# A change to a kernel

A Trainium2 kernel in raw Bass for eight cores. Each change is traced through the code before it is run; then its result is given, and at the end why.

## The inputs

From the reference program:

~~~python
kernel_name = 'mk_seq_preln_d1_jaxref_1024_941ef7'
def setup_inputs(seed: int = 0):
    np.random.seed(seed)
    _w = jnp.asarray
    def _L0_attn_setup():
        import jax, jax.numpy as jnp
        import numpy as np
        INF_APPROX = 1e+30
        ROTARY_BASE = 10000.0
        D_HEAD = 128
        def _rope(x, base=ROTARY_BASE):
            _, length, _, width = x.shape
            half = width // 2
            positions = jnp.arange(length, dtype=x.dtype)
            dims = jnp.arange(half, dtype=x.dtype)
            ang_freqs = jnp.power(base, -dims / half)
            radians = positions[:, None] * ang_freqs[None, :]
            cos = jnp.cos(radians)[None, :, None, :]
            sin = jnp.sin(radians)[None, :, None, :]
            even, odd = jnp.split(x, 2, axis=-1)
            return jnp.concatenate([even * cos - odd * sin, even * sin + odd * cos], axis=-1)
        key = jax.random.key(seed)
        k1, k2, k3, k4, k5 = jax.random.split(key, 5)
        B, T, M, H, D = (2, 4096, 1024, 8, 128)
        n_layer = 24
        x = jax.random.normal(k1, (B, T, M), dtype=jnp.float32)
        std_qkv = M ** (-0.5)
        std_o = (M * 2 * n_layer) ** (-0.5)
        w_aq = jnp.zeros((M, H, D), dtype=jnp.float32)
        w_ak = std_qkv * jax.random.normal(k3, (M, H, D), dtype=jnp.float32)
        w_av = std_qkv * jax.random.normal(k4, (M, H, D), dtype=jnp.float32)
        w_ao = std_o * jax.random.normal(k5, (H, D, M), dtype=jnp.float32)
        return {'x': x, 'w_aq': w_aq, 'w_ak': w_ak, 'w_av': w_av, 'w_ao': w_ao}
    _L0_attn_in = _L0_attn_setup()
    def _L0_ffn_setup():
        import jax, jax.numpy as jnp
        import numpy as np
        D, H, E, K, S = (1024, 2048, 8, 2, 1)
        B, L = (4, 2048)
        key = jax.random.key(seed)
        ks = jax.random.split(key, 9)
        std = 0.02
        return {'x': jax.random.normal(ks[0], (B, L, D), dtype=jnp.float32), 'router_w': jax.random.normal(ks[1], (E, D), dtype=jnp.float32) * std, 'experts_bias': jnp.zeros((E,), dtype=jnp.float32), 'w1': jax.random.normal(ks[2], (E, D, H), dtype=jnp.float32) * std, 'w3': jax.random.normal(ks[3], (E, D, H), dtype=jnp.float32) * std, 'w2': jax.random.normal(ks[4], (E, H, D), dtype=jnp.float32) * std, 'sw1': jax.random.normal(ks[5], (S, D, H), dtype=jnp.float32) * std, 'sw3': jax.random.normal(ks[6], (S, D, H), dtype=jnp.float32) * std, 'sw2': jax.random.normal(ks[7], (S, H, D), dtype=jnp.float32) * std}
    _L0_ffn_in = _L0_ffn_setup()
    _d = {
        "L0_attn_x": _L0_attn_in["x"],
        "L0_attn_w_aq": _L0_attn_in["w_aq"],
        "L0_attn_w_ak": _L0_attn_in["w_ak"],
        "L0_attn_w_av": _L0_attn_in["w_av"],
        "L0_attn_w_ao": _L0_attn_in["w_ao"],
        "L0_ffn_router_w": _L0_ffn_in["router_w"],
        "L0_ffn_experts_bias": _L0_ffn_in["experts_bias"],
        "L0_ffn_w1": _L0_ffn_in["w1"],
        "L0_ffn_w3": _L0_ffn_in["w3"],
        "L0_ffn_w2": _L0_ffn_in["w2"],
        "L0_ffn_sw1": _L0_ffn_in["sw1"],
        "L0_ffn_sw3": _L0_ffn_in["sw3"],
        "L0_ffn_sw2": _L0_ffn_in["sw2"],
    }
    _x0 = _d["L0_attn_x"]
    _d["L0_attn_x"] = jax.random.normal(jax.random.fold_in(jax.random.key(seed), 1), (8, 2048, 1024), dtype=_x0.dtype)
    del _x0
    return _d
~~~

## The kernel

This version passes the check below. Parts that the changes do not touch are left out, as marked.

~~~python
import numpy as np
import ml_dtypes
import concourse.bass as bass
import concourse.mybir as mybir
from concourse.bass_utils import run_bass_kernel_spmd
from contextlib import ExitStack
F32 = mybir.dt.float32
BF16 = mybir.dt.bfloat16
I32 = mybir.dt.int32
AF = mybir.ActivationFunctionType
ALU = mybir.AluOpType
AX = mybir.AxisListType
T = 2048
DM = 1024
NH = 8
DH = 128
NE = 8
HF = 2048
KC = DM // 128
NTT = T // 128
NB = 39
NSH = NTT
NBLK = NSH + NB
NEG = -1e30
EPS = 1e-5
VP = 130
XR = 10
SKIP = 8192
def host_consts():
# ... lines 30 to 34 left out
    sn = np.concatenate([np.sin(rad), np.sin(rad)], 0)
    csn = np.concatenate([cs, sn], 1).astype(np.float32)
    r = np.arange(128)
    ident = np.eye(128)
    tri = np.where(r[:, None] > r[None, :], NEG, 0.0)
    rot = np.zeros((128, 128))
    rot[r[:64], r[:64] + 64] = -1.0
    rot[r[:64] + 64, r[:64]] = 1.0
    before = np.where(r[:, None] < r[None, :], 1.0, 0.0)
    cb = np.concatenate([ident, tri, rot.T, before, np.ones((128, 128))], 1).astype(ml_dtypes.bfloat16)
    row = np.concatenate([8.0 - np.arange(8), 128.0 * np.arange(16), np.arange(NB)])
    cf = np.concatenate([np.tile(row, (128, 1)), np.arange(2)[None, :] * 128 + r[:, None],
                         np.arange(8)[None, :] * 128 + r[:, None], np.full((128, 1), -0.5),
                         np.full((128, 1), 0.5)], 1).astype(np.float32)
    ci = (np.arange(NTT)[None, :] * 128 + r[:, None]).astype(np.int32)
    tb0 = np.zeros((NB * 128, 2), dtype=np.int32)
    tb0[:, 0] = T + np.tile(r, NB)
    return {"c_csn": csn, "c_b": np.ascontiguousarray(cb), "c_f": np.ascontiguousarray(cf),
            "c_i": np.ascontiguousarray(ci), "c_tb": tb0,
            "c_zf": np.zeros((128, DM), dtype=np.float32),
            "c_zb": np.zeros((128, DM), dtype=ml_dtypes.bfloat16)}
NCF = 8 + 16 + NB + 2 + 8 + 2
def build_nc():
    nc = bass.Bass("TRN2", target_bir_lowering=False)
    def inp(name, shape, dt):
        return nc.dram_tensor(name, shape, dt, kind="ExternalInput").ap()
    x_d = inp("x", [T, DM], F32)
    wq_d = inp("wq", [128, 8192], F32)
    wk_d = inp("wk", [128, 8192], F32)
    wv_d = inp("wv", [128, 8192], F32)
    wo_d = inp("wo", [128, 8192], F32)
    rw_d = inp("rw", [128, 64], F32)
    eb_d = inp("eb", [NE], F32)
    w13_d = inp("w13", [(NE + 1) * 2 * 128, 16384], F32)
    w2_d = inp("w2", [(NE + 1) * 8 * 128, 2048], F32)
    csn_d = inp("c_csn", [128, 2 * T], F32)
    cb_d = inp("c_b", [128, 640], BF16)
    cf_d = inp("c_f", [128, NCF], F32)
    ci_d = inp("c_i", [128, NTT], I32)
    tb0_d = inp("c_tb", [NB * 128, 2], I32)
    zf_d = inp("c_zf", [128, DM], F32)
    zb_d = inp("c_zb", [128, DM], BF16)
    out_d = nc.dram_tensor("out", [T + 128, DM], F32, kind="ExternalOutput").ap()
    w13b_d = nc.dram_tensor("w13b", [(NE - 1) * 2 * 128, 16384], BF16).ap()
    xn2_d = nc.dram_tensor("xn2", [T + 128, DM], BF16).ap()
    tb_d = nc.dram_tensor("tb", [NB * 128, 2], I32).ap()
    def sb(name, n, dt=BF16):
        return nc.alloc_sbuf_tensor(name, [128, n], dt)
    w13 = sb("w13s", 32768)
    w2v = sb("w2v", NTT * NH * VP)
    ot = sb("ot", 8 * T)
    wvo = sb("wvo", 8192)
    al = sb("al", 21504)
    xr_t = sb("xr", 3 * DM, F32)
    xn_t = sb("xn", 2 * DM)
    cb = sb("cb", 640)
    cf = sb("cf", NCF, F32)
    rwT = sb("rwT", 64)
    bias_rep = sb("bias_rep", 8, F32)
    stat = sb("stat", 4 * 12, F32)
    mv = sb("mv", 4 * 2, F32)
    lnp = sb("lnp", 4 * 3, F32)
    mxs = sb("mxs", 8, F32)
    negm = sb("negm", 2, F32)
    rl = sb("rl", 8, F32)
    lg = sb("lg", 128, F32)
    ci = sb("ci", NTT, I32)
    wvo_f = wvo[:, :].bitcast(F32)
    wvo_i = wvo[:, :].bitcast(I32)
    r_c, r_oh1, r_oh2 = (wvo_f[:, i * 128:(i + 1) * 128] for i in range(3))
    r_m = wvo_f[:, 384:480]
    r_e = wvo_f[:, 480:512]
    r_b = wvo_f[:, 512:512 + NB * 3]
    r_sel = wvo[:, 1280:1408]
    slot_i = wvo_i[:, 704:736]
    pk = wvo_i[:, 736:800]
    idx13 = wvo_i[:, 800:800 + NB * 2]
    idx2 = wvo_i[:, 960:960 + NB * 8]
    tbl = wvo_i[:, 1280:1280 + NB * 2]
    identb, trimask, rotm = cb[:, 0:128], cb[:, 128:256], cb[:, 256:384]
    beforem, onesm = cb[:, 384:512], cb[:, 512:640]
    w8 = cf[:, 0:8]
    thr = cf[:, 8:24]
    iob = cf[:, 24:24 + NB]
    pcol13 = cf[:, 24 + NB:26 + NB]
    pcol2 = cf[:, 26 + NB:34 + NB]
    mhalf = cf[:, 34 + NB:35 + NB]
    phalf = cf[:, 35 + NB:36 + NB]
    wq_s = w13[:, 0:8192]
    wk_s = w13[:, 8192:16384]
    xnT = w13[:, 16384:32768]
    va = w2v[:, :].rearrange("p (t h c) -> p t h c", t=NTT, h=NH)
    w2_s = w2v[:, 0:16384]
    def qk_s(h, which):
        o = (h % 2) * 4096 + which * 2048
        return al[:, o:o + 2048]
    cs_s = al[:, 8192:10240]
    sn_s = al[:, 10240:12288]
    pt = [al[:, 12288 + i * 512:12288 + (i + 1) * 512] for i in range(4)]
    qb = [al[:, 14336 + i * 512:14336 + (i + 1) * 512] for i in range(2)]
    sq = [al[:, 15360 + i * 512:15360 + (i + 1) * 512] for i in range(2)]
    obf = [al[:, 16384 + i * 512:16384 + (i + 1) * 512] for i in range(2)]
    alf = al[:, :].bitcast(F32)
    t1a = [alf[:, 8704 + i * 512:8704 + (i + 1) * 512] for i in range(2)]
    t1b = [alf[:, 9728 + i * 512:9728 + (i + 1) * 512] for i in range(2)]
    xn2T = [al[:, i * 1024:(i + 1) * 1024] for i in range(XR)]
    eo = [al[:, 10240 + i * 512:10240 + (i + 1) * 512] for i in range(4)]
    eoT = [al[:, 12288 + i * 2048:12288 + (i + 1) * 2048] for i in range(2)]
    slu = [al[:, 16384 + i * 512:16384 + (i + 1) * 512] for i in range(2)]
    yt = [alf[:, 8704 + i * 1024:8704 + (i + 1) * 1024] for i in range(2)]
    xr = [xr_t[:, i * DM:(i + 1) * DM] for i in range(3)]
    xn = [xn_t[:, i * DM:(i + 1) * DM] for i in range(2)]
    otf = ot[:, :].bitcast(F32)
    xl = [otf[:, i * DM:(i + 1) * DM] for i in range(8)]
    def xs_of(g):
        return xl[g % 8] if g < NTT else xr[g % 3]
    xrb = xr_t[:, :].bitcast(BF16)
    xgT = [xrb[:, i * 1024:(i + 1) * 1024] for i in range(2)]
    yt3 = yt + [xr[2]]
    def yt_of(n):
        return yt[n % 2] if n < NSH else yt3[(n - NSH) % 3]
    def yt_free(n):
        return n - 1 if n < NSH + 2 else n - 2
    ps = [nc.alloc_psum_tensor(f"ps{i}", [128, 512], F32).ap() for i in range(8)]
    psb = [p[:, :].bitcast(BF16) for p in ps]
    stack = ExitStack()
    nc._ch_stack = stack
    def sem(name):
        return stack.enter_context(nc.semaphore(name))
    ld_c = sem("ld_c")
    ld_ci = sem("ld_ci")
    ld_xl = [sem(f"ld_xl{i}") for i in range(8)]
    ld_w = [sem(f"ld_w{i}") for i in range(3)]
    ld_wo = sem("ld_wo")
    ld_tab = sem("ld_tab")
    ld_x = [sem(f"ld_x{i}") for i in range(3)]
    init_d = sem("init_d")
    st_x2 = [sem(f"st_x2{i}") for i in range(3)]
    st_xn = [sem(f"st_xn{i}") for i in range(2)]
    precast = sem("precast")
    ls13 = [sem(f"ls13_{i}") for i in range(4)]
    ls2 = [sem(f"ls2_{i}") for i in range(8)]
    l13 = [sem(f"l13_{i}") for i in range(2)]
    st_w = [sem(f"st_w{i}") for i in range(2)]
    cp_w = sem("cp_w")
    l2 = [sem(f"l2_{i}") for i in range(8)]
    ld_xg = [sem(f"ld_xg{i}") for i in range(2)]
    acc_y = sem("acc_y")
    sc_tb = sem("sc_tb")
    ld_tb = sem("ld_tb")
    vone = sem("vone")
    ln_st = sem("ln_st")
    ln_ag = sem("ln_ag")
    ln_pl = sem("ln_pl")
    xn_act = sem("xn_act")
    ln_tp = sem("ln_tp")
    ln_te = sem("ln_te")
    v_pe = sem("v_pe")
    v_evd = sem("v_evd")
    v_eva = sem("v_eva")
    pj_pe = sem("pj_pe")
    rp_qb = sem("rp_qb")
    rp_rot = sem("rp_rot")
    rp_cos = sem("rp_cos")
    rp_sin = sem("rp_sin")
    rp_out = sem("rp_out")
    sq_pl = sem("sq_pl")
    nm_pe = sem("nm_pe")
    mx_dve = sem("mx_dve")
    ng_pl = sem("ng_pl")
    sc_pe = sem("sc_pe")
    ex_act = sem("ex_act")
    pv_pe = sem("pv_pe")
    rl_dve = sem("rl_dve")
    o_ev = sem("o_ev")
    ot_pe = sem("ot_pe")
    ot_ev = sem("ot_ev")
    wo_pe = sem("wo_pe")
    x2_dve = sem("x2_dve")
    lg_pe = sem("lg_pe")
    lg_ev = sem("lg_ev")
    rt = sem("rt")
    rt_act = sem("rt_act")
    rt_pe = sem("rt_pe")
    a_pe = sem("a_pe")
    si_act = sem("si_act")
    eo_dve = sem("eo_dve")
    tp_pe = sem("tp_pe")
    te_dve = sem("te_dve")
    w2f_pe = sem("w2f_pe")
    y_act = sem("y_act")
    y_dve = sem("y_dve")
    xt_pe = sem("xt_pe")
    xt_act = sem("xt_act")
    RT_SEL = 15
    RT_SLOT = 37
    RT_IDX = 54
    def steps(h):
        s = 0
        for qc in range(4):
            for kt in range(4 * qc + 4):
                yield s, qc, kt
                s += 1
    QSTART = (0, 4, 12, 24)
    def sp_prog(e):
        e.dma_start(out=cb[:, :], in_=cb_d).then_inc(ld_c, 16)
        e.dma_start(out=cf[:, :], in_=cf_d).then_inc(ld_c, 16)
        for tt in range(NTT):
            if tt >= 8:
                e.wait_ge(xn_act, tt - 7)
            e.dma_start(out=xl[tt % 8], in_=x_d[tt * 128:(tt + 1) * 128, :]).then_inc(ld_xl[tt % 8], 16)
        e.dma_start(out=ci[:, :], in_=ci_d).then_inc(ld_ci, 16)
        e.dma_start(out=bias_rep[:, :],
                    in_=eb_d.rearrange("(a b) -> a b", a=1).broadcast_to([128, 8])).then_inc(ld_ci, 16)
        for g in range(NTT, NTT + 3):
            e.dma_start(out=xr[g % 3], in_=x_d[(g - 16) * 128:(g - 15) * 128, :]).then_inc(ld_x[g % 3], 16)
        e.dma_start(out=tb_d, in_=tb0_d).then_inc(init_d, 16)
        e.dma_start(out=xn2_d[T:T + 128, :], in_=zb_d).then_inc(init_d, 16)
        e.dma_start(out=out_d[T:T + 128, :], in_=zf_d).then_inc(init_d, 16)
        for tt in range(NTT):
            g = NTT + tt
            e.wait_ge(x2_dve, 2 * tt + 2)
            e.dma_start(out=out_d[tt * 128:(tt + 1) * 128, :], in_=xr[g % 3]).then_inc(st_x2[g % 3], 16)
            e.wait_ge(xn_act, g + 1)
            e.dma_start(out=xn2_d[tt * 128:(tt + 1) * 128, :], in_=xn[tt % 2]).then_inc(st_xn[tt % 2], 16)
            if tt + 3 < NTT:
                e.wait_ge(st_x2[g % 3], 16 * (tt // 3 + 1))
                e.dma_start(out=xr[g % 3], in_=x_d[(tt + 3) * 128:(tt + 4) * 128, :]).then_inc(ld_x[g % 3], 16)
        e.wait_ge(sc_tb, 16 * 32)
        e.dma_start(out=tbl[:, :].rearrange("p (b c) -> p b c", c=2),
                    in_=tb_d.rearrange("(b p) c -> p b c", p=128)).then_inc(ld_tb, 16)
        for i in range(3):
            e.wait_ge(st_x2[i], 16 * len(range((i - 16) % 3, 16, 3)))
        e.wait_ge(init_d, 48)
        e.wait_ge(acc_y, 16 * NBLK)
    def pool_ln(e, g):
        p = lnp[:, (g % 4) * 3:(g % 4) * 3 + 3]
        m = mv[:, (g % 4) * 2:(g % 4) * 2 + 2]
        e.wait_ge(ln_ag, g + 1)
        if g >= 4:
            e.wait_ge(xn_act, g - 3)
        e.tensor_scalar_add(p[:, 0:1], m[:, 1:2], EPS).then_inc(ln_pl, 1)
        e.wait_ge(ln_pl, 3 * g + 1)
        e.tensor_tensor(p[:, 1:2], p[:, 0:1], mhalf, ALU.pow).then_inc(ln_pl, 1)
        e.wait_ge(ln_pl, 3 * g + 2)
        e.tensor_scalar(p[:, 2:3], m[:, 0:1], p[:, 1:2], -1.0, ALU.mult, ALU.mult).then_inc(ln_pl, 1)
    def pool_rope(e, r):
        h, which, ts = r // 8, (r % 8) // 4, r % 4
        dst = qk_s(h, which)[:, ts * 512:(ts + 1) * 512]
        e.wait_ge(rp_cos, r + 1)
        e.wait_ge(rp_sin, r + 1)
        e.tensor_add(dst, t1a[r % 2], t1b[r % 2]).then_inc(rp_out, 1)
        e.wait_ge(rp_out, r + 1)
        if r >= 2:
            e.wait_ge(nm_pe, r - 1)
        e.tensor_mul(sq[r % 2], dst, dst).then_inc(sq_pl, 1)
    def pool_bound(e, h):
        nm = negm[:, h % 2:h % 2 + 1]
        e.wait_ge(mx_dve, 2 * h + 2)
        if h >= 2:
            e.wait_ge(ex_act, 40 * (h - 1))
        e.tensor_mul(mxs[:, 2:3], mxs[:, 0:1], mxs[:, 1:2]).then_inc(ng_pl, 1)
        e.wait_ge(ng_pl, 4 * h + 1)
        e.tensor_scalar_add(mxs[:, 3:4], mxs[:, 2:3], 1e-30).then_inc(ng_pl, 1)
        e.wait_ge(ng_pl, 4 * h + 2)
        e.tensor_tensor(mxs[:, 4:5], mxs[:, 3:4], phalf, ALU.pow).then_inc(ng_pl, 1)
        e.wait_ge(ng_pl, 4 * h + 3)
        e.tensor_scalar_mul(nm, mxs[:, 4:5], -1.02 / DH).then_inc(ng_pl, 1)
    def pool_precast(e, i):
        e.dma_start(out=w13b_d[(i - 4) * 64:(i - 3) * 64, :], in_=w13_d[i * 64:(i + 1) * 64, :],
                    max_dma_last_dim=8192).then_inc(precast, 16)
    def pool_acc(e, lim, n):
        e.wait_ge(y_act, n + 1)
        e.wait_ge(y_dve, n + 1)
        if n > 0:
            e.wait_ge(acc_y, 16 * n)
        if n < NSH:
            g = NTT + n
            e.wait_ge(st_x2[g % 3], 16 * (n // 3 + 1))
            e.dma_start(out=out_d[n * 128:(n + 1) * 128, :], in_=yt_of(n),
                        accum_op=ALU.add).then_inc(acc_y, 16)
        else:
            b = n - NSH
            if b == 0:
                e.wait_ge(init_d, 48)
            e.indirect_dma_start(out=out_d, out_offset=bass.IndirectOffsetOnAxis(ap=tbl[:, 2 * b:2 * b + 1], axis=0),
                                 in_=yt_of(n), in_offset=None, bounds_check=lim, oob_is_err=True,
                                 compute_op=ALU.add).then_inc(acc_y, 16)
    def pool_g13(e, lim, b, k):
        if b < NE:
            e.wait_ge(precast, 16 * 4 * b)
        e.wait_ge(a_pe, 4 * (NSH + b - 1) + 2 * k + 2)
        e.indirect_dma_start(out=w13[:, k * 16384:(k + 1) * 16384], out_offset=None, in_=w13b_d[0:256 * min(b, NE - 1), :],
                             in_offset=bass.IndirectOffsetOnAxis(ap=idx13[:, 2 * b + k:2 * b + k + 1], axis=0),
                             bounds_check=lim, oob_is_err=False).then_inc(l13[k], 16)
    def pool_stage(e, c):
        e.wait_ge(wo_pe, 32)
        e.dma_start(out=ot[:, c * 8192:(c + 1) * 8192], in_=w13_d[0:128, c * 8192:(c + 1) * 8192],
                    max_dma_last_dim=8192).then_inc(st_w[c], 16)
    def pool_w2first(e, j):
        e.wait_ge(w2f_pe, 8 * (NSH - 1) + j + 1)
        e.dma_start(out=w2_s[:, j * 2048:(j + 1) * 2048],
                    in_=w2_d[j * 128:(j + 1) * 128, :]).then_inc(l2[j], 16)
    def pool_g2(e, lim, b, j):
        e.wait_ge(w2f_pe, 8 * (NSH + b - 1) + j + 1)
        e.indirect_dma_start(out=w2_s[:, j * 2048:(j + 1) * 2048], out_offset=None, in_=w2_d[0:NE * 1024, :],
                             in_offset=bass.IndirectOffsetOnAxis(ap=idx2[:, 8 * b + j:8 * b + j + 1], axis=0),
                             bounds_check=lim, oob_is_err=False).then_inc(l2[j], 16)
    def pool_xg(e, lim, b):
        if b >= 2:
            e.wait_ge(xt_pe, b - 1)
        e.indirect_dma_start(out=xn[b % 2], out_offset=None, in_=xn2_d,
                             in_offset=bass.IndirectOffsetOnAxis(ap=tbl[:, 2 * b:2 * b + 1], axis=0),
                             bounds_check=lim, oob_is_err=True).then_inc(ld_xg[b % 2], 16)
    def pool_prog(e):
        limt = e.to_reg(T + 127)
        lims = e.to_reg(NB * 128 - 1)
        lim13s = [e.to_reg(256 * x - 1) for x in range(1, NE)]
        lim2 = e.to_reg(NE * 1024 - 1)
        e.dma_start(out=wvo[:, :], in_=wv_d, max_dma_last_dim=8192).then_inc(ld_w[0], 16)
        e.dma_start(out=wq_s, in_=wq_d, max_dma_last_dim=8192).then_inc(ld_w[1], 16)
        e.dma_start(out=wk_s, in_=wk_d, max_dma_last_dim=8192).then_inc(ld_w[2], 16)
        e.dma_start(out=al[:, 8192:12288], in_=csn_d, max_dma_last_dim=8192).then_inc(ld_tab, 16)
        e.dma_start(out=rwT[:, :], in_=rw_d).then_inc(ld_tab, 16)
        e.memset(va[:, :, :, 128:129], 1.0).then_inc(vone, 1)
        e.wait_ge(ld_c, 32)
        npc = 4
        for g in range(NTT):
            pool_ln(e, g)
            if g in (7, 11, 15):
                pool_precast(e, npc)
                npc += 1
        for r in range(64):
            pool_rope(e, r)
            if r % 8 == 7:
                pool_bound(e, r // 8)
            if r % 5 == 4:
                pool_precast(e, npc)
                npc += 1
            if r == 7:
                e.wait_ge(v_pe, 32)
                e.dma_start(out=wvo[:, :], in_=wo_d, max_dma_last_dim=8192).then_inc(ld_wo, 16)
        e.wait_ge(pj_pe, 64)
        for c in range(4):
            i = NE * 2 + c // 2
            e.dma_start(out=w13[:, c * 8192:(c + 1) * 8192],
                        in_=w13_d[i * 128:(i + 1) * 128, (c % 2) * 8192:(c % 2 + 1) * 8192],
                        max_dma_last_dim=8192).then_inc(ls13[c], 16)
        e.wait_ge(pv_pe, 320)
        for j in range(8):
            i = NE * 8 + j
            e.dma_start(out=w2_s[:, j * 2048:(j + 1) * 2048],
                        in_=w2_d[i * 128:(i + 1) * 128, :]).then_inc(ls2[j], 16)
        pool_ln(e, 16)
        pool_ln(e, 17)
        for n in range(NSH):
            if 2 * n + 2 < NTT:
                pool_ln(e, 16 + 2 * n + 2)
            if n >= 1:
                pool_acc(e, limt, n - 1)
            if 2 * n + 3 < NTT:
                pool_ln(e, 16 + 2 * n + 3)
            if npc < NE * 4 - 4:
                pool_precast(e, npc)
                npc += 1
            if n == 10:
                e.wait_ge(init_d, 48)
                e.wait_ge(rt, RT_SLOT)
            if 10 <= n < 14:
                for i in range(8 * (n - 10), 8 * (n - 9)):
                    e.indirect_dma_start(
                        out=tb_d, out_offset=bass.IndirectOffsetOnAxis(ap=slot_i[:, i:i + 1], axis=0),
                        in_=pk[:, 2 * i:2 * i + 2], in_offset=None,
                        bounds_check=lims, oob_is_err=True).then_inc(sc_tb, 16)
            if n == 14:
                e.wait_ge(ld_tb, 16)
                e.wait_ge(st_xn[0], 128)
                e.wait_ge(st_xn[1], 128)
                e.wait_ge(ln_tp, 32)
                pool_xg(e, limt, 0)
                pool_xg(e, limt, 1)
            if n in (9, 11):
                pool_stage(e, (n - 9) // 2)
            if n == NSH - 1:
                for c in (2, 3):
                    e.wait_ge(a_pe, 4 * n + c + 1)
                    e.dma_start(out=w13[:, c * 8192:(c + 1) * 8192],
                                in_=w13_d[128:256, (c % 2) * 8192:(c % 2 + 1) * 8192],
                                max_dma_last_dim=8192).then_inc(l13[1], 16)
        for n in range(NSH, NBLK):
            b = n - NSH
            e.wait_ge(a_pe, 4 * n + 1)
            if b > 1:
                pool_g2(e, lim2, b - 1, 6)
                pool_g2(e, lim2, b - 1, 7)
            if b == 0:
                for j in range(8):
                    pool_w2first(e, j)
                e.wait_ge(rt, RT_IDX)
            if b + 1 < NB:
                pool_g13(e, lim13s[min(b, NE - 2)], b + 1, 0)
            if b > 0:
                for j in range(3):
                    pool_g2(e, lim2, b, j)
            pool_acc(e, limt, n - 1)
            e.wait_ge(a_pe, 4 * n + 3)
            if b + 2 < NB:
                pool_xg(e, limt, b + 2)
            if b > 0:
                for j in range(3, 6):
                    pool_g2(e, lim2, b, j)
            if b + 1 < NB:
                pool_g13(e, lim13s[min(b, NE - 2)], b + 1, 1)
            if 1 <= b <= 3:
                for i in range((1, 2, 1)[b - 1]):
                    pool_precast(e, npc)
                    npc += 1
        pool_g2(e, lim2, NB - 1, 6)
        pool_g2(e, lim2, NB - 1, 7)
        pool_acc(e, limt, NBLK - 1)
    def pe_proj(e, r, k0, k1):
        h, which, ts = r // 8, (r % 8) // 4, r % 4
        w = wq_s if which == 0 else wk_s
        if k0 == 0:
            if r >= 2:
                e.wait_ge(rp_cos, r - 1)
                e.wait_ge(rp_qb, r - 1)
            else:
                e.wait_ge(v_evd, 16)
                e.wait_ge(v_eva, 16)
                e.wait_ge(ln_te, 16)
            e.wait_ge(ld_w[1 + which], 16)
        for kc in range(k0, k1):
            mm = e.matmul(ps[r % 2], w[:, kc * 1024 + h * 128:kc * 1024 + (h + 1) * 128],
                          xnT[:, kc * T + ts * 512:kc * T + ts * 512 + 512], start=kc == 0, stop=kc == KC - 1)
            if kc == KC - 1:
                mm.then_inc(pj_pe, 1)
    def pe_rot(e, r, n_ot):
        e.wait_ge(rp_qb, r + 1)
        if r > 0:
            e.wait_ge(rp_sin, r)
        if n_ot > 0:
            e.wait_ge(ot_ev, n_ot)
        e.matmul(ps[2], rotm, qb[r % 2], start=True, stop=True).then_inc(rp_rot, 1)
    def pe_nrm(e, r):
        e.wait_ge(sq_pl, r + 1)
        if r % 4 == 0 and r > 0:
            e.wait_ge(mx_dve, r // 4)
        e.matmul(ps[3], onesm, sq[r % 2], start=r % 4 == 0, stop=r % 4 == 3).then_inc(nm_pe, 1)
    def pe_score(e, h, s, qc, kt):
        k = 40 * h + s
        if s == 0:
            e.wait_ge(rp_out, 8 * h + 8)
        if k >= 2:
            e.wait_ge(ex_act, k - 1)
        c0 = 128 * max(kt - 4 * qc, 0)
        diag = kt >= 4 * qc
        sbk = ps[4 + k % 2]
        mm = e.matmul(sbk[:, c0:512], qk_s(h, 1)[:, kt * 128:(kt + 1) * 128],
                      qk_s(h, 0)[:, qc * 512 + c0:(qc + 1) * 512], start=True, stop=True)
        if diag:
# ... lines 496 to 510 left out
    def pe_ot(e, i, n_rot):
        e.wait_ge(o_ev, 2 * i + 2)
        e.wait_ge(rp_sin, n_rot)
        if i > 0:
            e.wait_ge(ot_ev, i)
        for q in range(4):
            mm = e.transpose(psb[2][:, q * 128:(q + 1) * 128], obf[i % 2][:, q * 128:(q + 1) * 128], identb)
        mm.then_inc(ot_pe, 1)
    def pe_wo(e, tt, n_c):
        if tt > 0:
            e.wait_ge(x2_dve, 2 * tt)
        if n_c > 0:
            e.wait_ge(y_act, n_c)
            e.wait_ge(y_dve, n_c)
        for hf in range(2):
            for h in range(NH):
                mm = e.matmul(ps[6 + hf], ot[:, h * T + tt * 128:h * T + (tt + 1) * 128],
                              wvo[:, h * 1024 + hf * 512:h * 1024 + (hf + 1) * 512], start=h == 0, stop=h == NH - 1)
            mm.then_inc(wo_pe, 1)
    def pe_lnt(e, g, bank):
        e.wait_ge(xn_act, g + 1)
        for kc in range(KC):
            mm = e.transpose(psb[bank][:, kc * 128:(kc + 1) * 128], xn[g % 2][:, kc * 128:(kc + 1) * 128], identb)
        mm.then_inc(ln_tp, 1)
    def pe_lt(e, tt):
        if tt > 0:
            e.wait_ge(ln_te, 16 + tt)
            e.wait_ge(lg_ev, tt)
        pe_lnt(e, 16 + tt, 3)
    def pe_lg(e, tt):
        e.wait_ge(ln_te, 16 + tt + 1)
        for kc in range(KC):
            mm = e.matmul(ps[3][:, 0:8], xn2T[tt % XR][:, kc * 128:(kc + 1) * 128], rwT[:, kc * 8:(kc + 1) * 8],
                          start=kc == 0, stop=kc == KC - 1)
        mm.then_inc(lg_pe, 1)
    def pe_a(e, n, c):
        cc = 4 * n + c
        if cc >= 2:
            e.wait_ge(si_act, cc - 1)
            e.wait_ge(eo_dve, cc - 1)
        if n < NSH:
            e.wait_ge(ls13[c], 16)
            e.wait_ge(ln_te, 16 + n + 1)
            xs = xn2T[n % XR]
        else:
            b = n - NSH
            if c >= 2:
                e.wait_ge(l13[1], 16 * (b + 2))
            elif b > 0:
                e.wait_ge(l13[0], 16 * b)
            else:
                e.wait_ge(cp_w, 4 * c + 4)
            e.wait_ge(xt_act, b + 1)
            xs = xgT[b % 2]
        for kc in range(KC):
            w = c * 8192 + kc * 1024
            e.matmul(ps[cc % 2], xs[:, kc * 128:(kc + 1) * 128], w13[:, w:w + 512], start=kc == 0, stop=kc == KC - 1)
            mm = e.matmul(ps[4 + cc % 2], xs[:, kc * 128:(kc + 1) * 128], w13[:, w + 512:w + 1024],
                          start=kc == 0, stop=kc == KC - 1)
        mm.then_inc(a_pe, 1)
    def pe_t(e, n, c):
        cc = 4 * n + c
        e.wait_ge(eo_dve, cc + 1)
        if cc > 0:
            e.wait_ge(te_dve, cc)
        for q in range(4):
            mm = e.transpose(psb[2][:, q * 128:(q + 1) * 128], eo[cc % 4][:, q * 128:(q + 1) * 128], identb)
        mm.then_inc(tp_pe, 1)
    def pe_c(e, n, n_wo):
        e.wait_ge(te_dve, 4 * n + 4)
        e.wait_ge(x2_dve, 2 * n_wo)
        if n > 0:
            e.wait_ge(y_act, n)
            e.wait_ge(y_dve, n)
        for hc in range(16):
            if hc % 2 == 0:
                if n < NSH:
                    e.wait_ge(ls2[hc // 2], 16)
                else:
                    e.wait_ge(l2[hc // 2], 16 * (n - NSH + 1))
            for hf in range(2):
                w = hc * 1024 + hf * 512
                mm = e.matmul(ps[6 + hf], eoT[n % 2][:, hc * 128:(hc + 1) * 128], w2_s[:, w:w + 512],
                              start=hc == 0, stop=hc == 15)
            if hc % 2 == 1:
                mm.then_inc(w2f_pe, 1)
    def pe_xt(e, b):
        e.wait_ge(ld_xg[b % 2], 16 * (b // 2 + 1))
        if b > 0:
            e.wait_ge(xt_act, b)
        for kc in range(KC):
            mm = e.transpose(psb[3][:, kc * 128:(kc + 1) * 128], xn[b % 2][:, kc * 128:(kc + 1) * 128], identb)
        mm.then_inc(xt_pe, 1)
    def pe_rank(e):
        sel3 = r_sel[:, :].rearrange("p (t x) -> p t x", x=8)
        e.wait_ge(rt, RT_SEL)
        e.matmul(ps[3][:, 0:128], beforem, r_sel[:, :], start=True, stop=False, skip_group_check=True)
        for tt in range(NTT - 1):
            m = NTT - 1 - tt
            e.matmul(ps[3][:, (tt + 1) * 8:128], onesm, sel3[:, tt:tt + 1, :].broadcast_to([128, m, 8]),
                     start=False, stop=False, skip_group_check=True)
        for tt in range(NTT):
            mm = e.matmul(ps[3][:, 128:136], onesm, r_sel[:, tt * 8:(tt + 1) * 8], start=False,
                          stop=tt == NTT - 1, skip_group_check=True)
        mm.then_inc(rt_pe, 1)
    def pe_prog(e):
        e.wait_ge(ld_c, 32)
        for tt in range(NTT + 1):
            if tt < NTT:
                if tt >= 2:
                    e.wait_ge(ln_te, tt - 1)
                pe_lnt(e, tt, 2 + tt % 2)
            if tt > 0:
                v = tt - 1
                e.wait_ge(ln_te, v + 1)
                e.wait_ge(ld_w[0], 16)
                if v >= 2:
                    e.wait_ge(v_evd, v - 1)
                    e.wait_ge(v_eva, v - 1)
                for hf in range(2):
                    for kc in range(KC):
                        mm = e.matmul(ps[4 * (v % 2) + hf], xnT[:, kc * T + v * 128:kc * T + (v + 1) * 128],
                                      wvo[:, kc * 1024 + hf * 512:kc * 1024 + (hf + 1) * 512],
                                      start=kc == 0, stop=kc == KC - 1)
# ... lines 635 to 678 left out
        for n in range(NBLK):
# ... lines 680 to 692 left out
            pe_t(e, n, 0)
            if NSH - 1 <= n < NBLK - 1:
                pe_xt(e, n + 1 - NSH)
            if n == 9:
                pe_rank(e)
# ... lines 698 to 710 left out
    def dve_stats(e, g):
        st = stat[:, (g % 4) * 12:(g % 4) * 12 + 12]
        if g < NTT:
            e.wait_ge(ld_xl[g % 8], 16 * (g // 8 + 1))
        else:
            e.wait_ge(x2_dve, 2 * (g - NTT) + 2)
        if g >= 4:
            e.wait_ge(ln_pl, 3 * (g - 3))
        e.bn_stats(st[:, 0:6], xs_of(g)[:, 0:512]).then_inc(ln_st, 1)
        e.bn_stats(st[:, 6:12], xs_of(g)[:, 512:1024]).then_inc(ln_st, 1)
        e.wait_ge(ln_st, 2 * g + 2)
        e.bn_aggr(mv[:, (g % 4) * 2:(g % 4) * 2 + 2], st).then_inc(ln_ag, 1)
    def dve_cos(e, r):
        e.wait_ge(rp_qb, r + 1)
        if r == 0:
            e.wait_ge(ld_tab, 32)
        if r >= 2:
            e.wait_ge(rp_out, r - 1)
        ts = r % 4
        e.tensor_mul(t1a[r % 2], ps[r % 2], cs_s[:, ts * 512:(ts + 1) * 512]).then_inc(rp_cos, 1)
    def dve_sin(e, r):
        ts = r % 4
        e.wait_ge(rp_rot, r + 1)
        if r >= 2:
            e.wait_ge(rp_out, r - 1)
        e.tensor_mul(t1b[r % 2], ps[2], sn_s[:, ts * 512:(ts + 1) * 512]).then_inc(rp_sin, 1)
    def dve_mx(e, r):
        q = r // 4
        e.wait_ge(nm_pe, r + 1)
        if q >= 2:
            e.wait_ge(ng_pl, 4 * (q // 2))
        e.reduce_max(mxs[:, q % 2:q % 2 + 1], ps[3], axis=AX.X).then_inc(mx_dve, 1)
    def dve_oev(e, i):
        h, qc = i // 4, i % 4
        e.wait_ge(pv_pe, 40 * h + QSTART[qc] + 4 * qc + 4)
        if i >= 2:
            e.wait_ge(ot_pe, i - 1)
        for k in range(2):
            o3 = ps[6 + k].rearrange("p (a c) -> p a c", a=2)
            r2 = rl[:, (i % 2) * 4 + 2 * k:(i % 2) * 4 + 2 * k + 2].rearrange("p (a c) -> p a c", c=1)
            e.reciprocal(r2, o3[:, :, 128:129]).then_inc(rl_dve, 1)
            e.wait_ge(rl_dve, 2 * i + k + 1)
            e.tensor_mul(obf[i % 2][:, k * 256:(k + 1) * 256].rearrange("p (a c) -> p a c", a=2), o3[:, :, 0:128],
                         r2.broadcast_to([128, 2, 128])).then_inc(o_ev, 1)
    def dve_otev(e, i):
        h, qc = i // 4, i % 4
        e.wait_ge(ot_pe, i + 1)
        e.tensor_copy(ot[:, h * T + qc * 512:h * T + (qc + 1) * 512], psb[2][:, 0:512]).then_inc(ot_ev, 1)
    def dve_x2(e, tt):
        g = NTT + tt
        e.wait_ge(ld_x[g % 3], 16 * (tt // 3 + 1))
        for hf in range(2):
            e.wait_ge(wo_pe, 2 * tt + hf + 1)
            xs = xr[g % 3][:, hf * 512:(hf + 1) * 512]
            e.tensor_add(xs, xs, ps[6 + hf]).then_inc(x2_dve, 1)
        dve_stats(e, g)
    def dve_lg(e, tt):
        e.wait_ge(lg_pe, tt + 1)
        e.tensor_add(lg[:, tt * 8:(tt + 1) * 8], ps[3][:, 0:8], bias_rep[:, :]).then_inc(lg_ev, 1)
    def dve_mul(e, n, c):
        cc = 4 * n + c
        e.wait_ge(a_pe, cc + 1)
        e.wait_ge(si_act, cc + 1)
        if cc >= 4:
            e.wait_ge(tp_pe, cc - 3)
        e.tensor_mul(eo[cc % 4], ps[4 + cc % 2], slu[cc % 2]).then_inc(eo_dve, 1)
    def dve_tev(e, n, c):
        cc = 4 * n + c
        e.wait_ge(tp_pe, cc + 1)
        if n >= 2:
            e.wait_ge(w2f_pe, 8 * (n - 1))
        e.tensor_copy(eoT[n % 2][:, c * 512:(c + 1) * 512], psb[2][:, 0:512]).then_inc(te_dve, 1)
    def dve_y(e, n):
        e.wait_ge(w2f_pe, 8 * n + 8)
        if n >= 2:
            e.wait_ge(acc_y, 16 * yt_free(n))
        if n < NSH:
            e.tensor_copy(yt_of(n)[:, 512:1024], ps[7]).then_inc(y_dve, 1)
        else:
            b = n - NSH
            e.wait_ge(ld_tb, 16)
            e.tensor_scalar_mul(yt_of(n)[:, 512:1024], ps[7],
                                tbl[:, 2 * b + 1:2 * b + 2].bitcast(F32)).then_inc(y_dve, 1)
    def r3(t, a=0):
        return t[:, a:a + 128].rearrange("p (t x) -> p t x", x=8)
    def rm(i):
        return r_m[:, i * 16:(i + 1) * 16]
    def bc8(t):
        return t.rearrange("p (t o) -> p t o", o=1).broadcast_to([128, 16, 8])
    def bce(t):
        return t.rearrange("p (o x) -> p o x", o=1).broadcast_to([128, 16, 8])
    def dve_route_top(e, rnd, k):
        src = lg if rnd == 0 else r_oh2
        if rnd == 0:
            e.wait_ge(lg_ev, 16)
        else:
            e.wait_ge(rt, k)
        e.tensor_reduce(rm(rnd), r3(src), AX.X, ALU.max).then_inc(rt, 1)
        e.wait_ge(rt, k + 1)
        e.tensor_tensor(r3(r_c), r3(src), bc8(rm(rnd)), ALU.is_equal).then_inc(rt, 1)
        e.wait_ge(rt, k + 2)
        e.tensor_tensor(r3(r_c), r3(r_c), bce(w8), ALU.mult).then_inc(rt, 1)
    def dve_route_hot(e, rnd, k):
        oh = r_oh1 if rnd == 0 else r_oh2
        e.wait_ge(rt, k + 3)
        e.tensor_reduce(rm(2), r3(r_c), AX.X, ALU.max).then_inc(rt, 1)
# ... lines 817 to 821 left out
        if rnd == 0:
            e.scalar_tensor_tensor(r_oh2[:, :], r_oh1[:, :], NEG, lg[:, :], ALU.mult, ALU.add).then_inc(rt, 1)
        else:
            e.tensor_sub(rm(3), rm(0), rm(1)).then_inc(rt, 1)
            e.tensor_add(r_sel[:, :], r_oh1[:, :], r_oh2[:, :]).then_inc(rt, 1)
# ... lines 827 to 847 left out
    def dve_route_cum(e):
        k = RT_SEL + 8
        for sh, src, dst in ((1, nb, ca), (2, ca, cb8), (4, cb8, ca)):
            e.wait_ge(rt, k)
            e.tensor_copy(dst[:, 0:sh], src[:, 0:sh]).then_inc(rt, 1)
            e.tensor_add(dst[:, sh:8], src[:, sh:8], src[:, 0:8 - sh]).then_inc(rt, 1)
            k += 2
# ... lines 855 to 871 left out
    def dve_route_blk(e):
        k = RT_SLOT
        e.tensor_scalar(ea, iob, ca[:, 0:1], None, ALU.is_ge).then_inc(rt, 1)
        k += 1
        for x in range(1, 8):
            src, dst = (ea, eb2) if x % 2 else (eb2, ea)
            e.wait_ge(rt, k)
            e.scalar_tensor_tensor(dst, iob, ca[:, x:x + 1], src, ALU.is_ge, ALU.add).then_inc(rt, 1)
            k += 1
        e.wait_ge(rt, k)
        e.tensor_scalar_min(ea, eb2, 7.0).then_inc(rt, 1)
# ... lines 883 to 899 left out
    def dve_unstage(e, c, q0):
        e.wait_ge(a_pe, 4 * (NSH - 1) + c + 1)
        e.wait_ge(st_w[c], 16)
        for q in range(q0, q0 + 2):
            o = c * 8192 + q * 2048
            e.tensor_copy(w13[:, o:o + 2048], ot[:, o:o + 2048]).then_inc(cp_w, 1)
    def dve_prog(e):
        for tt in range(3):
# ... lines 908 to 923 left out
        for h in range(NH):
            for s, qc, kt in steps(h):
                if kt == 4 * qc + 3:
                    dve_oev(e, 4 * h + qc)
                if h + 1 < NH:
# ... lines 929 to 933 left out
                    if s in (21, 33):
                        dve_mx(e, r0 + (3 if s == 21 else 7))
                if (s == 2 and h > 0) or s in (7, 16, 28):
                    dve_otev(e, n_ot)
# ... lines 938 to 944 left out
        for n in range(NBLK):
# ... lines 946 to 954 left out
            if n == 10:
                dve_route_slot(e)
            if n == NSH - 1:
                dve_unstage(e, 0, 0)
            dve_mul(e, n, 1)
            if n > 0:
                dve_y(e, n - 1)
            dve_tev(e, n, 0)
            if n == NSH - 1:
                dve_unstage(e, 0, 2)
            if n == 8:
# ... lines 966 to 969 left out
            dve_tev(e, n, 1)
            if n == NSH - 1:
                dve_unstage(e, 1, 0)
            if 2 * n + 3 < NTT:
# ... lines 974 to 983 left out
            dve_tev(e, n, 2)
            if n == NSH - 1:
                dve_unstage(e, 1, 2)
            if n == 8:
# ... lines 988 to 992 left out
    def act_apply(e, g):
        p = lnp[:, (g % 4) * 3:(g % 4) * 3 + 3]
        e.wait_ge(ln_pl, 3 * g + 3)
        if g >= 2:
            e.wait_ge(ln_tp, g - 1)
        if g >= NTT + 2:
            e.wait_ge(st_xn[g % 2], 16 * ((g - NTT) // 2))
        e.activation(xn[g % 2], xs_of(g), AF.Identity, bias=p[:, 2:3], scale=p[:, 1:2]).then_inc(xn_act, 1)
    def act_lte(e, tt):
        e.wait_ge(ln_tp, 16 + tt + 1)
        if tt >= XR:
            e.wait_ge(a_pe, 4 * (tt - XR) + 4)
        e.activation(xn2T[tt % XR], psb[3], AF.Copy).then_inc(ln_te, 1)
    def act_qb(e, r):
        e.wait_ge(pj_pe, r + 1)
        if r >= 2:
            e.wait_ge(rp_rot, r - 1)
        e.activation(qb[r % 2], ps[r % 2], AF.Copy).then_inc(rp_qb, 1)
    def act_exp(e, h, s, qc, kt):
        k = 40 * h + s
        c0 = 128 * max(kt - 4 * qc, 0)
        if s == 0:
            e.wait_ge(ng_pl, 4 * h + 4)
        e.wait_ge(sc_pe, k + 1)
        if k >= 4:
            e.wait_ge(pv_pe, k - 3)
        e.activation(pt[k % 4][:, c0:512], ps[4 + k % 2][:, c0:512], AF.Exp, bias=negm[:, h % 2:h % 2 + 1],
                     scale=1.0 / DH).then_inc(ex_act, 1)
    def act_silu(e, n, c):
        cc = 4 * n + c
        e.wait_ge(a_pe, cc + 1)
        if cc >= 2:
            e.wait_ge(eo_dve, cc - 1)
        e.activation(slu[cc % 2], ps[cc % 2], AF.Silu).then_inc(si_act, 1)
    def act_y(e, n):
        e.wait_ge(w2f_pe, 8 * n + 8)
        if n >= 2:
            e.wait_ge(acc_y, 16 * yt_free(n))
        if n < NSH:
            e.activation(yt_of(n)[:, 0:512], ps[6], AF.Copy).then_inc(y_act, 1)
        else:
            b = n - NSH
            e.wait_ge(ld_tb, 16)
            e.activation(yt_of(n)[:, 0:512], ps[6], AF.Copy,
                         scale=tbl[:, 2 * b + 1:2 * b + 2].bitcast(F32)).then_inc(y_act, 1)
    def act_prog(e):
# ... lines 1039 to 1062 left out
        for n in range(NBLK):
# ... lines 1064 to 1069 left out
            if n > 0:
                act_y(e, n - 1)
            if NSH - 1 <= n < NBLK - 1:
                b = n + 1 - NSH
                e.wait_ge(xt_pe, b + 1)
                e.activation(xgT[b % 2], psb[3], AF.Copy).then_inc(xt_act, 1)
# ... lines 1076 to 1095 left out
def kernel(L0_attn_x, L0_attn_w_aq, L0_attn_w_ak, L0_attn_w_av, L0_attn_w_ao,
# ... lines 1097 to 1101 left out
    def f32(a):
        return np.asarray(a, dtype=np.float32)
    def rows(w, n):
        return np.ascontiguousarray(f32(w).reshape(n, 128, -1).transpose(1, 0, 2).reshape(128, -1))
# ... lines 1106 to 1111 left out
    eb = np.ascontiguousarray(f32(L0_ffn_experts_bias))
    w1 = np.concatenate([f32(L0_ffn_w1), f32(L0_ffn_sw1)], axis=0).reshape(NE + 1, 8, 128, 4, 512)
    w3 = np.concatenate([f32(L0_ffn_w3), f32(L0_ffn_sw3)], axis=0).reshape(NE + 1, 8, 128, 4, 512)
    w13 = np.stack([w1, w3], axis=4).transpose(0, 3, 2, 1, 4, 5).reshape(NE + 1, 2, 2, 128, 8192)
    w13 = np.ascontiguousarray(w13.transpose(0, 1, 3, 2, 4)).reshape(-1, 16384)
    w2 = np.concatenate([f32(L0_ffn_w2), f32(L0_ffn_sw2)], axis=0).reshape(NE + 1, 8, 2, 128, 1024)
    w2 = np.ascontiguousarray(w2.transpose(0, 1, 3, 2, 4)).reshape(-1, 2048)
    if _nc_cache is None:
        _nc_cache = build_nc()
    nc = _nc_cache
    shared = {"wq": wq, "wk": wk, "wv": wv, "wo": wo, "rw": rw, "eb": eb, "w13": w13, "w2": w2, **_consts}
    in_maps = [dict(shared, x=np.ascontiguousarray(x[bi])) for bi in range(8)]
    res = run_bass_kernel_spmd(nc, in_maps, core_ids=list(range(8)))
    return np.stack([np.asarray(r["out"], dtype=np.float32)[:T] for r in res.results], axis=0)
~~~

## The check

Each version is built for the chip and then run in the instruction-level simulator with its race detector on. The run must end, and the outputs must be finite and agree with the reference within bounds. A version can fail by a data race, a semaphore race, a deadlock, NaN or inf, wrong values, a read of memory that it has not written, or a refusal by the build. The simulator fills memory that was never written with NaN and refuses most reads of bytes that still belong to an earlier tile.

## Change 1, to the kernel above

~~~diff
--- before.py
+++ after.py
@@ -76,6 +76,8 @@
     zb_d = inp("c_zb", [128, DM], BF16)
     out_d = nc.dram_tensor("out", [T + 128, DM], F32, kind="ExternalOutput").ap()
     w13b_d = nc.dram_tensor("w13b", [(NE - 1) * 2 * 128, 16384], BF16).ap()
+    w13z_d = nc.dram_tensor("w13z", [128, 16384], BF16).ap()
+    w2z_d = nc.dram_tensor("w2z", [512, 2048], BF16).ap()
     xn2_d = nc.dram_tensor("xn2", [T + 128, DM], BF16).ap()
     tb_d = nc.dram_tensor("tb", [NB * 128, 2], I32).ap()
     def sb(name, n, dt=BF16):
@@ -172,6 +174,10 @@
     st_x2 = [sem(f"st_x2{i}") for i in range(3)]
     st_xn = [sem(f"st_xn{i}") for i in range(2)]
     precast = sem("precast")
+    cast_z13 = sem("cast_z13")
+    cast_z2 = sem("cast_z2")
+    lz13 = sem("lz13")
+    lz2 = sem("lz2")
     ls13 = [sem(f"ls13_{i}") for i in range(4)]
     ls2 = [sem(f"ls2_{i}") for i in range(8)]
     l13 = [sem(f"l13_{i}") for i in range(2)]
@@ -263,6 +269,16 @@
         e.wait_ge(sc_tb, 16 * 32)
         e.dma_start(out=tbl[:, :].rearrange("p (b c) -> p b c", c=2),
                     in_=tb_d.rearrange("(b p) c -> p b c", p=128)).then_inc(ld_tb, 16)
+        e.wait_ge(cast_z13, 32)
+        for c in (2, 3):
+            e.wait_ge(a_pe, 4 * (NSH - 1) + c + 1)
+            e.dma_start(out=w13[:, c * 8192:(c + 1) * 8192],
+                        in_=w13z_d[:, (c % 2) * 8192:(c % 2 + 1) * 8192]).then_inc(lz13, 16)
+        e.wait_ge(cast_z2, 16)
+        for j in range(4, 8):
+            e.wait_ge(w2f_pe, 8 * (NSH - 1) + j + 1)
+            e.dma_start(out=w2_s[:, j * 2048:(j + 1) * 2048],
+                        in_=w2z_d[(j - 4) * 128:(j - 3) * 128, :]).then_inc(lz2, 16)
         for i in range(3):
             e.wait_ge(st_x2[i], 16 * len(range((i - 16) % 3, 16, 3)))
         e.wait_ge(init_d, 48)
@@ -303,6 +319,15 @@
     def pool_precast(e, i):
         e.dma_start(out=w13b_d[(i - 4) * 64:(i - 3) * 64, :], in_=w13_d[i * 64:(i + 1) * 64, :],
                     max_dma_last_dim=8192).then_inc(precast, 16)
+    def pool_precast7(e, q):
+        r = (NE - 2) * 256 + q * 16
+        e.dma_start(out=w13b_d[r:r + 16, :], in_=w13_d[r + 256:r + 272, :],
+                    max_dma_last_dim=8192).then_inc(precast, 16)
+    def pool_cast_z13(e, i):
+        e.dma_start(out=w13z_d[i * 64:(i + 1) * 64, :], in_=w13_d[128 + i * 64:128 + (i + 1) * 64, :],
+                    max_dma_last_dim=8192).then_inc(cast_z13, 16)
+    def pool_cast_z2(e):
+        e.dma_start(out=w2z_d[:, :], in_=w2_d[512:1024, :]).then_inc(cast_z2, 16)
     def pool_acc(e, lim, n):
         e.wait_ge(y_act, n + 1)
         e.wait_ge(y_dve, n + 1)
@@ -322,7 +347,7 @@
                                  compute_op=ALU.add).then_inc(acc_y, 16)
     def pool_g13(e, lim, b, k):
         if b < NE:
-            e.wait_ge(precast, 16 * 4 * b)
+            e.wait_ge(precast, 16 * (4 * b if b < 7 else 40))
         e.wait_ge(a_pe, 4 * (NSH + b - 1) + 2 * k + 2)
         e.indirect_dma_start(out=w13[:, k * 16384:(k + 1) * 16384], out_offset=None, in_=w13b_d[0:256 * min(b, NE - 1), :],
                              in_offset=bass.IndirectOffsetOnAxis(ap=idx13[:, 2 * b + k:2 * b + k + 1], axis=0),
@@ -413,14 +438,12 @@
                 e.wait_ge(ln_tp, 32)
                 pool_xg(e, limt, 0)
                 pool_xg(e, limt, 1)
+            if n in (3, 5):
+                pool_cast_z13(e, (n - 3) // 2)
+            if n == 7:
+                pool_cast_z2(e)
             if n in (9, 11):
                 pool_stage(e, (n - 9) // 2)
-            if n == NSH - 1:
-                for c in (2, 3):
-                    e.wait_ge(a_pe, 4 * n + c + 1)
-                    e.dma_start(out=w13[:, c * 8192:(c + 1) * 8192],
-                                in_=w13_d[128:256, (c % 2) * 8192:(c % 2 + 1) * 8192],
-                                max_dma_last_dim=8192).then_inc(l13[1], 16)
         for n in range(NSH, NBLK):
             b = n - NSH
             e.wait_ge(a_pe, 4 * n + 1)
@@ -428,7 +451,7 @@
                 pool_g2(e, lim2, b - 1, 6)
                 pool_g2(e, lim2, b - 1, 7)
             if b == 0:
-                for j in range(8):
+                for j in range(4):
                     pool_w2first(e, j)
                 e.wait_ge(rt, RT_IDX)
             if b + 1 < NB:
@@ -436,6 +459,8 @@
             if b > 0:
                 for j in range(3):
                     pool_g2(e, lim2, b, j)
+            if 1 <= b <= 5:
+                pool_precast7(e, 3 * b - 3)
             pool_acc(e, limt, n - 1)
             e.wait_ge(a_pe, 4 * n + 3)
             if b + 2 < NB:
@@ -443,12 +468,14 @@
             if b > 0:
                 for j in range(3, 6):
                     pool_g2(e, lim2, b, j)
+            if 1 <= b <= 5:
+                pool_precast7(e, 3 * b - 2)
             if b + 1 < NB:
                 pool_g13(e, lim13s[min(b, NE - 2)], b + 1, 1)
-            if 1 <= b <= 3:
-                for i in range((1, 2, 1)[b - 1]):
-                    pool_precast(e, npc)
-                    npc += 1
+            if 1 <= b <= 5:
+                pool_precast7(e, 3 * b - 1)
+            if b == 5:
+                pool_precast7(e, 15)
         pool_g2(e, lim2, NB - 1, 6)
         pool_g2(e, lim2, NB - 1, 7)
         pool_acc(e, limt, NBLK - 1)
@@ -555,7 +582,10 @@
         else:
             b = n - NSH
             if c >= 2:
-                e.wait_ge(l13[1], 16 * (b + 2))
+                if b > 0:
+                    e.wait_ge(l13[1], 16 * b)
+                else:
+                    e.wait_ge(lz13, 32)
             elif b > 0:
                 e.wait_ge(l13[0], 16 * b)
             else:
@@ -586,8 +616,12 @@
             if hc % 2 == 0:
                 if n < NSH:
                     e.wait_ge(ls2[hc // 2], 16)
+                elif hc < 8:
+                    e.wait_ge(l2[hc // 2], 16 * (n - NSH + 1))
+                elif n > NSH:
+                    e.wait_ge(l2[hc // 2], 16 * (n - NSH))
                 else:
-                    e.wait_ge(l2[hc // 2], 16 * (n - NSH + 1))
+                    e.wait_ge(lz2, 16 * (hc // 2 - 3))
             for hf in range(2):
                 w = hc * 1024 + hf * 512
                 mm = e.matmul(ps[6 + hf], eoT[n % 2][:, hc * 128:(hc + 1) * 128], w2_s[:, w:w + 512],
~~~

### Trace

1. The hunks, in order.
 - DRAM: new `w13z` [128,16384] and `w2z` [512,2048], both BF16.
 - Semaphores: new `cast_z13`, `cast_z2`, `lz13`, `lz2`.
 - `sp_prog`: after the `tbl` load, two loads into `w13` (c = 2, 3) and four into `w2_s` (j = 4..7).
 - New helpers: `pool_precast7`, `pool_cast_z13`, `pool_cast_z2`.
 - `pool_g13`: the precast threshold for b = 7 becomes 16*40.
 - `pool_prog`: z-casts at n = 3, 5, 7. The c = 2, 3 loads at n = 15 are removed with their `a_pe` waits. `pool_w2first` covers j 0..3. Sixteen `precast7` calls replace four precasts.
 - `pe_a`: the c >= 2 waits move to `lz13` and a shifted `l13[1]`. `pe_c`: the j >= 4 waits move to `lz2` and a shifted `l2`.

2. Who writes the new DRAM before it is read? `pool_cast_z13(e, 0)` copies `w13_d` rows 128..191 to `w13z` rows 0..63, and i = 1 copies 192..255 to 64..127. That is all 128 rows, the same rows as the removed load of `w13_d[128:256]`. SP reads after `e.wait_ge(cast_z13, 32)`, the sum of both increments. `w2z` rows 0..511 come from `w2_d[512:1024]`, that is j = 4..7 at 128 rows each, and SP waits for `cast_z2` 16, the only increment. Both waits need every write landed.

3. Operand legality. The casts F32 to BF16 are issued by Pool; the Trainium skill says casting DMAs belong to the GpSimd path. SP's loads are BF16 to BF16, so SP casts nothing. `w13z_d` column slices are [128,8192], equal to `w13[:, c*8192:(c+1)*8192]`: 16 KiB runs. `w2z` slices are [128,2048], equal to the `w2_s` slice. The DRAM-to-DRAM cast of [512,2048] has equal shapes and two contiguous sides. No SBUF or PSUM is added.

4. Does the precast split cover expert 7? `npc` starts at 4, gains 3 in the LN loop and 12 at r = 4, 9, .., 59, reaching 19. With `npc < NE * 4 - 4` it gains 9 at n = 0..8, reaching 28. So 24 copies fill `w13b` rows 0..1535. `pool_precast7` starts at r = 6*256 = 1536. For b = 1 q is 0, 1, 2; for b = 3 it is 6, 7, 8; for b = 5 it is 12, 13, 14, then 15. The last writes 1776..1791 from `w13_d` rows 2032..2047. The table is complete, with 24 + 16 = 40 increments.

5. Thresholds. `pool_g13` for block 1 waits 64, for block 6 384 (the first 24 copies), for block 7 640 (all 40). Block 7 is gathered in loop b = 6, after every `precast7` was issued in loops 1..5, so the wait can be met. Can a gather touch rows being written? Block 6 takes `w13b_d[0:256 * min(b, NE - 1), :]` = rows 0..1535, while `precast7` writes from 1536. Blocks 7 and later pass behind the 640 wait. The gather ranges and the `lim13s` choice are untouched.

6. `w13` right half. SP's c = 2 write waits `a_pe` 4*15+3 = 63, which n = 15, c = 2 posts (cc = 62); c = 3 waits 64. PE block 0 waits `lz13` 32 for both c = 2 and c = 3: the sum of two increments, so completion order is irrelevant. Block 1's gather waits `a_pe` 4*16+4 = 68, after PE consumed all of block 0. `l13[1]` now has only gathers: block 1 waits 16, block 20 waits 320, block 38 waits 608, each the b-th increment. The old two initial increments explain the dropped +2.

7. `w2_s`. For j 0..3 there is one first load plus one gather per block, so `16 * (n - NSH + 1)` is right. For j 4..7 there are only gathers from b = 1, so n = 17 waits 16 and n = 54 waits 608. SP's j = 4 write waits `w2f_pe` 125, j = 7 waits 128: PE has finished that slice of n = 15. The block 1 gather of j = 4 waits `w2f_pe` 133, after PE's block 0 read of the slice.

8. Is `lz2` sound? Four SP loads share it, and PE waits 16, 32, 48, 64 for j = 4..7. SP does not wait between loads except for `w2f_pe` 125..128, posted four matmuls apart, so two can be in flight. The Trainium skill warns that SP DMAs do not complete in issue order and that two in flight on one semaphore can let an intermediate wait pass early. On silicon the wait for 16 is therefore not a strict proof for j = 4.

9. Does the check object to that form? The kernel known to pass has it: 24 of its precasts on `precast` are issued by Pool before the first wait, and then `e.wait_ge(precast, 16 * 4 * b)` at 64, with the gather reading only the first rows. No other wait holds those copies apart. Intermediate thresholds over one issuing engine's queue were accepted there. That queue is Pool's and `lz2` is on SP's, so it is evidence and not proof. In timing, PE reaches block 0's `pe_c` after the c = 2, 3 work of block 0, so the loads have time to land.

10. Deadlock? SP's new waits come after the `tbl` load; nothing other than the new loads depends on SP there. `cast_z13` and `cast_z2` are issued at n = 3, 5, 7 on Pool without waits. PE's block 0 needs `lz13`, which needs `a_pe` 64 from block 15. `w2f_pe` 125..128 come from block 15's `pe_c`, which waits only `ls2` and older semaphores. Pool loses its `a_pe` waits of 63 and 64, but its next wait is `a_pe` 65, which is stronger. The middle of the PE loop is left out; its calls are not altered.

11. At the end, all new increments were waited for: `precast` 640, `cast_z13` 32, `cast_z2` 16, `lz13` 32, `lz2` 64. The final `acc_y` wait covers the output.

12. Counts, rows and reuse close. The riskiest access is PE's read of `w2_s` j = 4 behind `lz2` 16. It is held by `e.wait_ge(lz2, 16 * (hc // 2 - 3))`, sound if SP's loads count in order, as the accepted `precast` waits suggest. A pass is forecast, with a semaphore race as the chief alternative.

Verdict before the run: it passes the check (chance of passing: 62 in 100).

### Result

The version failed with a semaphore race.

~~~text
SemaphoreRace: PE (I-9403) waits for semaphore $128 lz2 >= 16, which can be met by SP (I-179) (incremented it to 16) and also by SP (I-185) (incremented it to 64): on hardware the wait may pass after either.
~~~

## Trying a fix

Step 8 found this fault. The four SP loads share `lz2`, so completions from the j = 4 to j = 7 loads can together supply PE's first 16. Each slice needs its own count. Separate semaphores keep the slice-by-slice start that one wait for 64 would give up.

~~~diff
--- before.py
+++ after.py
@@ -178,5 +178,5 @@
     cast_z2 = sem("cast_z2")
     lz13 = sem("lz13")
-    lz2 = sem("lz2")
+    lz2 = [sem(f"lz2_{i}") for i in range(4)]
     ls13 = [sem(f"ls13_{i}") for i in range(4)]
     ls2 = [sem(f"ls2_{i}") for i in range(8)]
@@ -279,5 +279,5 @@
             e.wait_ge(w2f_pe, 8 * (NSH - 1) + j + 1)
             e.dma_start(out=w2_s[:, j * 2048:(j + 1) * 2048],
-                        in_=w2z_d[(j - 4) * 128:(j - 3) * 128, :]).then_inc(lz2, 16)
+                        in_=w2z_d[(j - 4) * 128:(j - 3) * 128, :]).then_inc(lz2[j - 4], 16)
         for i in range(3):
             e.wait_ge(st_x2[i], 16 * len(range((i - 16) % 3, 16, 3)))
@@ -622,5 +622,5 @@
                     e.wait_ge(l2[hc // 2], 16 * (n - NSH))
                 else:
-                    e.wait_ge(lz2, 16 * (hc // 2 - 3))
+                    e.wait_ge(lz2[hc // 2 - 4], 16)
             for hf in range(2):
                 w = hc * 1024 + hf * 512
~~~

Each `lz2` semaphore now receives exactly one increment of 16, and PE waits for all of it before that slice's matmuls, so no other load can meet the wait. Three semaphores are added, which should fit. `lz13` and `cast_z13` are waited for at their totals. The remaining risk is a hidden report on `precast`, whose intermediate waits keep the form the passing kernel has but now sit beside smaller copies. Chance of passing: 85 in 100.

The patched version passed the check.

The run confirms that one semaphore for each slice removes the `lz2` race and that the `precast` waits raise no report. It was not run on a chip. The patch cures the fault and keeps the slice-by-slice start and the whole change. It costs three more semaphores. The printed code shows no second place to mend: `lz13` and `cast_z13` are waited for at their totals of 32.

## Why change 1 failed

The rule is in the Trainium skill's DMA page: two DMAs in flight on one semaphore can fill each other's count, because engines finish independently, so each in-flight slot needs its own semaphore. The page measured stale reads from this on trn2, so a run on a chip could go wrong: PE could multiply by the shared expert's old slice (this kernel not run there). Before the change, `pool_w2first` gave each slice its own `l2[j]`.

The trace in hindsight. Step 8 found the fault, but step 9 set it aside by saying of `precast` that "No other wait holds those copies apart". That is false. The first 24 copies are issued by n = 8. Later, `pool_acc` at n = 15 runs `e.wait_ge(acc_y, 16 * n)` with argument 14, so it waits 224 and covers the accumulate issued at n = 14.

By the skill, all 16 engines post a Pool DMA's count, and each post lands after that engine's earlier writes. The 24 copies have therefore landed before Pool's first `precast` wait of 64, and the `precast7` copies are issued after that. A wait up to 384 thus counts only landed copies, and 640 is the total. That the checker credits this is likely, not shown; the patched version passed with these waits unchanged.

SP's `lz2` loads have no such wait before PE's 16. Step 9's "time to land" is no ordering either. Step 12 then took "SP's loads count in order" as support, although step 8 had cited the skill against it. The `lz13` wait in step 6 is sound, because 32 is the total of its two increments.

To carry over. When several DMAs in flight increment one semaphore and a consumer waits for partial counts, look for a wait that proves the counted ones landed before any uncounted one is issued, or before the partial wait itself, as `acc_y` does for `precast`. A load that the wait does not count is also safe when it is issued only after that wait has passed. Before borrowing a passing semaphore as precedent, find the waits that protect it.
